# A change to a kernel

A Trainium2 kernel in raw Bass. Each change is traced through the code before it is run; then its result is given, and at the end why.

## The inputs

The reference program's inputs, by name, type and shape:

~~~text
x: float32 [32, 112, 512]
ctx_1024: float32 [32, 375, 256]
pos_1xS: int32 [1, 112]
mask_BxS_ik0: int32 [32, 112]
L0_xattn_W_mem: float32 [512, 256]
L0_xattn_W_gate: float32 [512, 1024]
L0_xattn_b_gate: float32 [512]
L0_xattn_norm_w: float32 [512]
L1_xattn_ln_in_w: float32 [512]
L1_xattn_ln_post_attn_w: float32 [512]
L1_xattn_ln_post_cross_w: float32 [512]
L1_xattn_v_qkv: float32 [512, 1536]
L1_xattn_l_qkv: float32 [512, 1536]
L1_xattn_v_dense: float32 [512, 512]
L1_xattn_l_dense: float32 [512, 512]
L1_xattn_cq_w: float32 [512, 256]
L1_xattn_ckv_w: float32 [256, 512]
L1_xattn_cdense_w: float32 [256, 512]
L1_xattn_v_gate: float32 [512, 1376]
L1_xattn_v_up: float32 [512, 1376]
L1_xattn_v_down: float32 [1376, 512]
L1_xattn_l_gate: float32 [512, 1376]
L1_xattn_l_up: float32 [512, 1376]
L1_xattn_l_down: float32 [1376, 512]
~~~

## The kernel

This version passes the check below. Parts that the changes do not touch are left out, as marked.

~~~python
from contextlib import ExitStack
import concourse.bass as bass
from concourse import mybir
F32 = mybir.dt.float32
F32R = mybir.dt.float32r
BF16 = mybir.dt.bfloat16
I32 = mybir.dt.int32
ALU = mybir.AluOpType
ACT = mybir.ActivationFunctionType
AX_X = mybir.AxisListType.X
P = 128
BATCHES, SEQ, DIM = 32, 112, 512
CTX, CDIM = 375, 256
NB = 4
GROUPS = BATCHES // NB
NT = NB * SEQ
KT = DIM // P
CT = CDIM // P
HEADS, HD = 16, 32
CHD = 16
QUADS = HEADS // 4
KC, NKC = 125, 3
CPAD = NB * CTX + 4
CEVEN = CTX + 1
# ... lines 25 to 35 left out
C_V = C_QK + 2 * KT * EXPERTS
C_CK = C_V + KT * EXPERTS
C_DENSE = C_CK + 1
C_CV = C_DENSE + KT * EXPERTS
C_CQ = C_CV + 1
C_CDENSE = C_CQ + CT
C_SPARE = C_CDENSE + KT // 2
CHUNKS = C_SPARE + 3
TILE = 512
TILES = BATCHES * SEQ // TILE + 1
TB = TILE // P
TOKENS = BATCHES * SEQ
# ... lines 48 to 60 stand in the diff
    return TILE_CHUNKS * tile + (3 * step + 4 if step < FT - 1 else TILE_CHUNKS - 1)
def f_pair(tile, n):
    return 4 + 2 * (((FT + 2) * tile + n) % 2)
class Signal:
    def __init__(self, ctx, nc, name, per_group=0, first=0):
        self.sem = ctx.enter_context(nc.semaphore(name))
        self.name, self.per_group, self.first = name, per_group, first
class Engine:
    def __init__(self, group):
        self.group, self.last, self.count = group, None, {}
    def at(self, signal, events):
        return signal.sem, self.group * signal.per_group + (signal.first + events)
    def next(self, signal):
        self.count[signal] = self.count.get(signal, 0) + 1
        self.last = signal
        return signal.sem, 1
    def own(self):
        return self.at(self.last, self.count[self.last])
# ... lines 79 to 81 left out
def split_products(pe, out, w_hi, w_lo, x_hi, x_lo, start, stop):
    first = pe.matmul(out, w_hi, x_hi, start=start, stop=False)
# ... lines 84 to 90 stand in the diff
                rope_tables, identity_in, causal_in, head_masks, mask_rows, slot_consts, before_in,
                rows, out_rows):
    with ExitStack() as ctx:
        def sb(name, shape, dt=F32):
            return ctx.enter_context(nc.sbuf_tensor(name, shape, dt))
        def signal(name, per_group=0, first=0):
            return Signal(ctx, nc, name, per_group, first)
        ps = ctx.enter_context(nc.psum_tensor("ps", [P, 8, 512], F32))
        w_raw = sb("w_raw", [P, RING, 512])
        w_hi, w_lo = sb("w_hi", [P, RING, 512], F32R), sb("w_lo", [P, RING, 512], F32R)
        v_hi, v_lo = sb("v_hi", [P, KT, NT], F32R), sb("v_lo", [P, KT, NT], F32R)
        l_hi, l_lo = sb("l_hi", [P, KT, NT], F32R), sb("l_lo", [P, KT, NT], F32R)
        m_hi, m_lo = sb("m_hi", [P, CT, CPAD], F32R), sb("m_lo", [P, CT, CPAD], F32R)
        wc_hi, wc_lo = sb("wc_hi", [P, CT, DIM], F32R), sb("wc_lo", [P, CT, DIM], F32R)
        h_hi, h_lo = sb("h_hi", [P, 2, TILE], F32R), sb("h_lo", [P, 2, TILE], F32R)
# ... lines 106 to 115 left out
        ident = sb("ident", [P, P])
        ident_b = sb("ident_b", [P, P], BF16)
        causal = sb("causal", [SEQ, NB, SEQ], BF16)
        ones_col = sb("ones_col", [P, 1])
        cos_t, sin_t = sb("cos_t", [P, SEQ]), sb("sin_t", [P, SEQ])
# ... lines 121 to 131 stand in the diff
            n = 1
            for s in shape:
                n *= s
            assert at + n <= ARENA
            flat = arena[0:parts, at:at + n]
            if len(shape) == 1:
                return flat
            names = "abcd"[:len(shape)]
            sizes = {c: s for c, s in zip(names[1:], shape[1:])}
            return flat.rearrange(f"p ({' '.join(names)}) -> p {' '.join(names)}", **sizes)
# ... lines 142 to 151 left out
        v_n = view(7168, (NB, DIM), SEQ)
        prob = view(9216, (2, HEADS, SEQ), SEQ)
# ... lines 154 to 162 stand in the diff
        act_t, act_a, act_h = view(12256, (2, TILE)), view(13280, (2, TILE)), view(14304, (2, TILE))
        f_y = view(0, (TB, DIM))
        fx_hi, fx_lo = (m[:].rearrange("p t c -> p (t c)")[:, 0:KT * TILE].rearrange("p (t c) -> p t c", t=KT)
                        for m in (m_hi, m_lo))
# ... lines 167 to 193 left out
        product = signal("product", CHUNKS, first=RING)
        scattered = signal("scattered", 16 * NB, first=16 * TB)
        dve_set, pe_set, act_set, pool_set = (signal(n) for n in (
            "dve_set", "pe_set", "act_set", "pool_set"))
        s0_done, pt0_done, am_done = (signal(n, NB) for n in ("s0_done", "pt0_done", "am_done"))
        sumsq_done, rstd_done = signal("sumsq_done", 2), signal("rstd_done", 3)
# ... lines 200 to 208 stand in the diff
                                        signal("mc_made", KT))
        tanh_gate, squared = signal("tanh_gate", KT), signal("squared", 2 * KT)
# ... lines 211 to 222 stand in the diff
        step = signal("step", DVE_STEPS)
        masks_made = signal("masks_made", 1)
# ... lines 225 to 230 left out
        res_made, normed = signal("res_made", 3 * KT), signal("normed", NORMED)
        norm_lo_even, ctx_lo_last = signal("norm_lo_even", NORMED // 2), signal("ctx_lo_last", 2)
        rotated, roped = signal("rotated", 2 * KT), signal("roped", 2 * KT)
# ... lines 234 to 244 stand in the diff
        f_turned, f_hi_made, f_lo_made = signal("f_turned"), signal("f_hi_made"), signal("f_lo_made")
# ... lines 246 to 254 stand in the diff
                  (causal_raw, causal_in),
                  (pos_i, pos.broadcast_to([SEQ, SEQ])), (mask_sb, mask_rows), (consts, slot_consts),
                  (before_sb, before_in)]
        rows_flat = rows.rearrange("t p j c -> (t p j) c")
        block = ctx.enter_context(nc.Block())
        def batch(b):
            return slice(b * SEQ, (b + 1) * SEQ)
        norm_parts = [(v_hi, v_lo, norm_v[1]), (l_hi, l_lo, norm_l[1]), (l_hi, l_lo, norm_v[2])]
        def over(signal, n=0):
            return signal.sem, GROUPS * signal.per_group + signal.first + n
# ... lines 265 to 267 left out
        def _(sp):
            for dst, src in loads:
                sp.dma_start(dst[:], src).then_inc(const_loaded.sem, 16)
            for dst, src in setups:
                sp.dma_start(dst, src).then_inc(setup_loaded.sem, 16)
            def load_tokens(group, ahead):
                sp.dma_start(tt_in[:].rearrange("p b s -> p (b s)"), mask[ahead:][group].broadcast_to([P, NT])).then_inc(
                    mask_loaded.sem, 16)
                sp.dma_start(x_in[:], x_t[ahead:][group]).then_inc(x_loaded.sem, 16)
            def load_memory(group, ahead):
                sp.dma_start(memt, mem_t[ahead:][group]).then_inc(memt_loaded.sem, 16)
                sp.dma_start(memn, mem_n[ahead:][group]).then_inc(memn_loaded.sem, 16)
            def load_chunk(c, row):
                sp.dma_start(w_raw[:, c % RING, :], row).then_inc(w_loaded[c % RING].sem, 16)
# ... lines 282 to 287 left out
            sp.wait_ge(dve_set.sem, DVE_SET)
            with sp.Fori(0, GROUPS) as g:
                e = Engine(g)
                following = sp.value_load(next_base[0:1, bass.ds(g, 1)], min_val=0, max_val=CHUNKS + TILE_CHUNKS)
                for c in range(RING, CHUNKS + RING):
                    sp.wait_ge(*e.at(w_lo_made, c - RING + 1))
                    load_chunk(c, weights[c] if c < CHUNKS else chunk_at(following, c - CHUNKS))
# ... lines 295 to 301 stand in the diff
            def load_rows(tile):
                sp.dma_start(f_x[:, tile % 2], rows[tile]).then_inc(f_x_loaded[tile % 2].sem, 16)
            load_rows(0)
            load_rows(1)
            for tile in range(TILES):
                base = sp.value_load(tile_base[0:1, tile:tile + 1], min_val=CHUNKS, max_val=CHUNKS + TILE_CHUNKS)
                for c in range(TILE_CHUNKS):
# ... lines 309 to 311 left out
                    sp.wait_ge(*over(w_lo_made, m - RING + 1))
                    load_chunk(m, chunk_at(base, c))
                    if c == 16 and 1 <= tile < TILES - 1:
                        sp.wait_ge(f_stored.sem, 16 * TB * tile)
                        load_rows(tile + 1)
            sp.wait_ge(f_stored.sem, 16 * TB * TILES)
            sp.wait_ge(mask_loaded.sem, 16 * (GROUPS + 1))
            sp.wait_ge(memn_loaded.sem, 16 * (GROUPS + 1))
        @block.gpsimd
        def _(pool):
# ... lines 322 to 335 left out
            with pool.Fori(0, GROUPS) as g:
# ... lines 337 to 345 left out
                def norm_lows(block, first=0, tiles=KT):
                    hi, lo, now = norm_parts[block]
# ... lines 348 to 358 left out
                def normalise(b):
                    pool.wait_ge(*e.at(rsum_made, b + 1))
                    for half in range(2 if b < 2 else 1):
                        now = prob[:, b % 2, 8 * half:8 * half + 8, :]
                        pool.tensor_tensor(now, now, rsum_s[:, b % 2, 8 * half:8 * half + 8].unsqueeze(
                            2).to_broadcast([SEQ, 8, SEQ]), ALU.mult).then_inc(*e.next(p_normed))
# ... lines 365 to 369 left out
                for s in range(2, NB + 1):
# ... lines 371 to 373 left out
                    pool.wait_ge(*e.at(ctx_hi_made, 2 * b + 2))
                    for lo, hi, now in ((v_lo, v_hi, ctx_v), (l_lo, l_hi, ctx_l)):
# ... lines 376 to 400 stand in the diff
                pool.wait_ge(*e.at(tok_named, 2))
                low_parts(C_CDENSE + RING)
# ... lines 403 to 433 left out
        def _(act):
# ... lines 435 to 455 left out
            def x_high(e, ahead):
                act.wait_ge(*e.at(x_loaded, 16 * (ahead + 1)))
                act.copy(v_hi[:], x_in[:]).then_inc(*e.next(x_hi_made))
# ... lines 459 to 464 left out
            with act.Fori(0, GROUPS) as g:
# ... lines 466 to 502 left out
                for t in range(KT):
                    product_of(C_GATE + t)
                    act.activation(gate_t[:, t, :], ps[:, (6 + t) % 8, 0:NT], ACT.Tanh,
                                          bias=half_b[:, t:t + 1], scale=0.5).then_inc(*e.next(tanh_gate))
# ... lines 507 to 511 left out
                def exponents(b):
                    act.wait_ge(*e.at(s_shifted, b + 1))
                    act.activation(prob[:, b % 2], prob[:, b % 2], ACT.Exp,
                                          scale=float(HD) ** -0.5).then_inc(*e.next(exp_done))
# ... lines 516 to 535 left out
                for s in range(2, NB + 2):
                    b = s - 2
                    for j in range(QUADS):
                        act.wait_ge(*e.at(pt_done, b * QUADS + j + 1))
# ... lines 540 to 557 left out
                act.wait_ge(*e.at(cv_done, 6))
                act.copy(m_hi[:, 0, 0:NB * CTX], ck[:, 0, :]).then_inc(*e.next(ck_hi_made))
# ... lines 560 to 597 stand in the diff
                for t in range(CT):
                    memory_high(e, 1, t)
# ... lines 600 to 603 left out
            def f_high_parts(end):
                for m in range(f_made[0], min(end, TILE_CHUNKS * TILES)):
                    slot = m % RING
                    act.wait_ge(*over(w_loaded[slot], 16 * (m // RING + 1)))
                    act.wait_ge(*over(product, m + 1 - RING))
                    act.copy(w_hi[:, slot, :], w_raw[:, slot, :]).then_inc(*e.next(w_hi_made))
                f_made[0] = max(f_made[0], end)
            def f_product_of(m):
                f_high_parts(m + RING)
                act.wait_ge(*over(product, m + 1))
            def f_squares(tile):
# ... lines 615 to 617 left out
                for j in range(TB):
                    act.activation(f_xn[:, j, :], f_x[:, tile % 2, j, 0:DIM], ACT.Square, scale=float(DIM) ** -0.5,
                                   accum_out=f_ss[:, tile % 2, j:j + 1]).then_inc(*e.next(f_squared))
            def f_input_high(tile):
                for t in range(KT):
                    act.wait_ge(*e.at(f_turned, KT * tile + t + 1))
                    act.activation(fx_hi[:, t, :], ps[:, f_pair(tile, t // 2) + t % 2, :], ACT.Copy,
                                   scale=norm_w[:, 3, t:t + 1]).then_inc(*e.next(f_hi_made))
# ... lines 626 to 629 left out
            for tile in range(TILES):
                for i in range(FT):
                    n = FT * tile + i
                    f_product_of(f_glu(tile, i))
                    act.activation(act_t[:, n % 2, :], ps[:, f_pair(tile, 2 + i), :], ACT.Tanh,
                                   scale=0.5).then_inc(*e.next(f_tanh))
# ... lines 636 to 644 left out
        def _(pe):
# ... lines 646 to 667 left out
            with pe.Fori(0, GROUPS) as g:
                e = Engine(g)
                def chunk(c):
                    pe.wait_ge(*e.at(w_lo_made, c + 1))
                    slot = c % RING
                    return w_hi[:, slot, :], w_lo[:, slot, :]
# ... lines 674 to 807 left out
                def key_tiles(first, end):
                    whi, wlo = chunk(C_CK)
                    for n in range(first, end):
# ... lines 811 to 813 left out
                        for k in range(CT):
                            w = slice((t * CT + k) * P, (t * CT + k + 1) * P)
                            m = slice(c * 500, (c + 1) * 500)
                            _, last = split_products(pe, ps[:, n % 4, 0:500], whi[:, w], wlo[:, w],
# ... lines 818 to 834 left out
                pe.wait_ge(*e.at(ck_made, 6))
                pe.wait_ge(*e.at(ctx_lo_made, 2 * (NB - 1)))
                pe.wait_ge(*e.at(ctx_lo_last, 1))
                for t in range(KT):
                    project(ps[:, t, 0:NT], C_DENSE + 2 * t, 0, P, KT, v_hi, v_lo, stop=False).then_inc(*e.next(product))
                    if t == 0:
                        pe.wait_ge(*e.at(ctx_lo_last, 2))
                    project(ps[:, t, 0:NT], C_DENSE + 2 * t + 1, 0, P, KT, l_hi, l_lo, start=False).then_inc(*e.next(product))
                vhi, vlo = chunk(C_CV)
                for n in range(6):
# ... lines 845 to 847 left out
                    if n == 4:
                        norm_row(3, 7)
# ... lines 850 to 856 stand in the diff
                        for k in range(CT):
                            w = slice(k * CDIM, (k + 1) * CDIM)
                            pe.matmul(out, m_hi[:, k, m], vhi[:, w], start=k == 0, stop=False)
                            pe.matmul(out, m_hi[:, k, m], vlo[:, w], start=False, stop=False)
                            last = pe.matmul(out, m_lo[:, k, m], vhi[:, w], start=False, stop=k == CT - 1)
                    last.then_inc(*e.next(cv_done))
                for t in range(CT):
                    whi, wlo = chunk(C_CQ + t)
# ... lines 865 to 941 stand in the diff
                        last = pe.transpose(ps[0:SEQ, 4 + b, t * P:(t + 1) * P], res[:, t, batch(b)], ident[:])
                        if b and t == 0:
                            last.then_inc(*e.next(product))
# ... lines 945 to 960 left out
            def f_gate_up(tile, i):
# ... lines 962 to 965 left out
                for up in range(2):
                    whi, wlo = f_chunk(f_glu(tile, i) + up)
                    for k in range(KT):
# ... lines 969 to 971 left out
                        _, last = split_products(pe, ps[:, f_pair(tile, 2 + i) + up, :], whi[:, w], wlo[:, w],
                                                 fx_hi[:, k, :], fx_lo[:, k, :], k == 0, k == KT - 1)
                    last.then_inc(*e.next(product))
            def f_project_down(tile, i):
                n = FT * tile + i
                whi, wlo = f_chunk(f_down(tile, i))
# ... lines 978 to 980 left out
                for j in range(TB):
                    c = slice(j * P, (j + 1) * P)
                    _, last = split_products(pe, ps[:, j, :], h_hi[:, n % 2, c], h_lo[:, n % 2, c], whi, wlo,
# ... lines 984 to 1001 left out
        def _(dve):
# ... lines 1003 to 1066 left out
            def low(out, source, high, signal, by=None):
                dve.tensor_tensor(out, source, high.bitcast(F32), ALU.subtract).then_inc(*(by or e).next(signal))
# ... lines 1069 to 1078 left out
            with dve.Fori(0, GROUPS) as g:
# ... lines 1080 to 1224 left out
                for s in range(NB + 3):
                    if s < NB:
                        dve.wait_ge(*e.at(s_done, s + 1))
                        now = ps[0:SEQ, 0:4, 0:NT].rearrange("p m (j s) -> p m j s", j=4)
# ... lines 1229 to 1238 left out
                    if 2 <= s - 1 < NB:
                        u = (s - 1) % 2
                        dve.wait_ge(*e.at(rsum_made, s))
                        dve.tensor_tensor(
                            prob[:, u, 8:, :], prob[:, u, 8:, :],
                            rsum_s[:, u, 8:].unsqueeze(2).to_broadcast([SEQ, 8, SEQ]),
                            ALU.mult).then_inc(*e.next(p_normed_late))
                    if s >= 3:
# ... lines 1247 to 1250 left out
                        now = ps[:, 6 + b % 2, 0:NT].rearrange("p (t s) -> p t s", t=KT)
                        for out, mask_of in ((ctx_v, is_v), (ctx_l, is_l)):
                            dve.tensor_tensor(out[:, b % 2], now,
                                                     mask_of[:, b, :].unsqueeze(1).to_broadcast([P, KT, SEQ]),
                                                     ALU.mult).then_inc(*e.next(ctx_split))
                    if s < NB:
                        dve.wait_ge(*e.at(exp_done, s + 1))
                        dve.tensor_reduce(rsum_s[:, s % 2, :], prob[:, s % 2], AX_X, ALU.add).then_inc(*e.next(step))
                        dve.wait_ge(*e.own())
                        dve.reciprocal(rsum_s[:, s % 2, :], rsum_s[:, s % 2, :]).then_inc(*e.next(rsum_made))
                b = NB - 1
                dve.wait_ge(*e.at(ctx_hi_made, 2 * b + 1))
                low(v_lo[:, :, batch(b)], ctx_v[:, b % 2], v_hi[:, :, batch(b)], ctx_lo_last)
                dve.wait_ge(*e.at(ctx_hi_made, 2 * b + 2))
                low(l_lo[:, :, batch(b)], ctx_l[:, b % 2], l_hi[:, :, batch(b)], ctx_lo_last)
# ... lines 1266 to 1272 stand in the diff
                    if n == 4:
# ... lines 1274 to 1320 stand in the diff
                    else:
                        dve.wait_ge(*e.at(cdense_even, t // 2 + 1))
# ... lines 1323 to 1337 left out
            def f_norm(tile):
                dve.wait_ge(*e.at(f_powered, tile + 1))
                for j in range(TB):
                    dve.tensor_scalar(f_xn[:, j, :], f_x[:, tile % 2, j, 0:DIM], f_rstd[:, tile % 2, j:j + 1], None,
                                      ALU.mult).then_inc(*e.next(f_normed))
# ... lines 1343 to 1360 left out
            for tile in range(TILES):
                for i in range(FT):
                    n, s = FT * tile + i, (FT * tile + i) % 2
                    bank = f_pair(tile, 2 + i)
# ... lines 1365 to 1380 left out
def kernel(**inputs):
# ... lines 1382 to 1428 left out
    before = np.zeros((SEQ, SEQ + BATCHES), np.float32)
    before[:, 0:SEQ] = np.triu(np.ones((SEQ, SEQ), np.float32))
    before[0:BATCHES, SEQ:] = np.triu(np.ones((BATCHES, BATCHES), np.float32), 1)
    angle = np.outer(np.arange(SEQ, dtype=np.float32),
                     np.float32(1) / np.float32(10000) ** (np.arange(0, HD, 2, dtype=np.float32) / np.float32(HD)))
    cos, sin = np.cos(angle), np.sin(angle)
    tables = np.stack([np.tile(np.concatenate([cos, cos], 1), (1, P // HD)),
# ... lines 1436 to 1443 stand in the diff
        "mem_t": mem.reshape(GROUPS, NB * CTX, CT, P).transpose(0, 3, 2, 1),
        "mem_n": mem.reshape(GROUPS, NB * NKC, KC, CDIM).transpose(0, 2, 1, 3),
# ... lines 1446 to 1472 left out
~~~

## The check

Each version is built for the chip and then run in the instruction-level simulator with its race detector on. The run must end, and the outputs must be finite and agree with the reference within bounds. A version can fail by a data race, a semaphore race, a deadlock, NaN or inf, wrong values, a read of memory that it has not written, or a refusal by the build. The simulator fills memory that was never written with NaN and refuses most reads of bytes that still belong to an earlier tile.

## Change 1, to the kernel above

~~~diff
--- before.py
+++ after.py
@@ -48,13 +48,16 @@
 ROW = DIM + 4
 TILE_CHUNKS = 3 * FT
 C_MLP = GROUPS * CHUNKS
-LAG = 3
+LAG = 2
+PAIRS = NB * HEADS // 2
+BLOCKS = 2 * CT
+BLOCK = PAIRS // BLOCKS
 RING = 7
 assert CHUNKS % RING == 0
 CV_BANKS = (4, 5, 2, 3, 4, 5)
 PE_SET, ACT_SET, DVE_SET, POOL_SET = CT + 3, KT + CT + 4, 47, 2
 NORMED = 3 * KT
-DVE_STEPS = 132
+DVE_STEPS = 70
 def f_glu(tile, step):
     return TILE_CHUNKS * tile + (3 * step - 1 if step else 0)
 def f_down(tile, step):
@@ -84,7 +87,10 @@
     pe.matmul(out, w_hi, x_lo, start=False, stop=False)
     return first, pe.matmul(out, w_lo, x_hi, start=False, stop=stop)
 def cross_unit(u):
-    return u // (2 * NB), u // 2 % NB, u % 2
+    t, b, quad = u // (4 * NB), u // 4 % NB, u // 2 % 2
+    return t, b, quad, u % 2
+def cross_block(n):
+    return n // 2, 2 * (n % 2), 6 + n % 2
 def cross_bank(u):
     return 2 - 2 * (u % 2)
 def build_xattn(nc, x_t, mem_t, mem_n, weights, w_gate_mem, w_mem, b_gate, norms, pos, mask,
@@ -121,11 +127,11 @@
         norm_w = sb("norm_w", [P, 4, KT])
         norm_w00, norm_w01 = sb("norm_w00", [P, KT]), sb("norm_w01", [P, KT])
         gate_b, half_b = sb("gate_b", [P, KT]), sb("half_b", [P, KT])
-        head_mask = sb("head_mask", [P, P // CHD + P // HD])
-        cmask, smask = head_mask[:, 0:P // CHD], head_mask[:, P // CHD:]
+        head_mask = sb("head_mask", [P, 2 + P // HD])
+        cmask, smask = head_mask[:, 0:2], head_mask[:, 2:]
         max0, sum0, rsum0 = (sb(n, [SEQ, NB]) for n in ("max0", "sum0", "rsum0"))
         max_s, rsum_s = sb("max_s", [SEQ, HEADS]), sb("rsum_s", [SEQ, 2, HEADS])
-        max_c, sum_c, rsum_c = (sb(n, [SEQ, 4, 2]) for n in ("max_c", "sum_c", "rsum_c"))
+        max_c, rsum_c = sb("max_c", [SEQ, 4, 2]), sb("rsum_c", [SEQ, 4, 4])
         ARENA = 16384
         arena = sb("arena", [P, ARENA])
         def view(at, shape, parts=P):
@@ -154,9 +160,10 @@
         prob_t = view(12800, (HEADS, SEQ), SEQ)
         ctx_v, ctx_l = view(14592, (2, KT, SEQ)), view(15488, (2, KT, SEQ))
         ck = view(0, (CT, NB * CTX))
-        cv = view(3000, (NB * NKC, HEADS // 2, 4 * CHD), KC)
+        cv = view(3000, (NB * NKC, HEADS, 2 * CHD), KC)
         cp = view(9144, (4, 2, CTX), SEQ)
-        cpt = view(12144, (2, 2, NKC * SEQ), KC)
+        cpt = view(12144, (4, 2, NKC * SEQ), KC)
+        co_raw, co_tok = view(14832, (2, NT)), view(14832 + 2 * NT, (2, 2 * P), SEQ)
         tok = view(14136, (NB, ROW))
         f_x = view(6080, (2, TB, ROW))
         f_xn = view(6080 + 2 * TB * ROW, (TB, TILE))
@@ -200,9 +207,9 @@
         s_done, pt_done = signal("s_done", NB), signal("pt_done", NB * QUADS)
         ctx_done = signal("ctx_done", NB)
         ck_done, cv_done = signal("ck_done", 5), signal("cv_done", 6)
-        PAIRS = NB * HEADS // 2
         cs_done, cpt_done = signal("cs_done", PAIRS), signal("cpt_done", PAIRS)
-        co_done, cdense_even = signal("co_done", CT), signal("cdense_even", KT // 2)
+        cquad_done, cdense_even = signal("cquad_done", PAIRS // 2), signal("cdense_even", KT // 2)
+        co_turned, cn_turned = signal("co_turned", BLOCKS), signal("cn_turned", BLOCKS)
         x_hi_made, m_hi_made, u_hi_made = (signal("x_hi_made", 1), signal("m_hi_made", CT),
                                            signal("u_hi_made", CT))
         p0_made, am_hi_made, mc_made = (signal("p0_made", NB), signal("am_hi_made", NB),
@@ -211,12 +218,10 @@
         norm_hi_made, ctx_hi_made = signal("norm_hi_made", NORMED), signal("ctx_hi_made", 2 * NB)
         v_made, exp_done, pt_made = (signal("v_made", NB), signal("exp_done", NB),
                                      signal("pt_made", NB * QUADS))
-        ck_made, ck_hi_made, cq_hi_made = (signal("ck_made", 6), signal("ck_hi_made", CT),
-                                           signal("cq_hi_made", CT))
-        cexp_done, cpt_made = signal("cexp_done", 2 * PAIRS), signal("cpt_made", PAIRS)
-        quad0_hi_made = signal("quad0_hi_made", 4)
-        cpt_odd_made = signal("cpt_odd_made", PAIRS // 2)
-        cctx_hi_made = signal("cctx_hi_made", CT)
+        ck_made, ck_hi_made, cq_hi_made = (signal("ck_made", 6), signal("ck_hi_made", 1),
+                                           signal("cq_hi_made", 2 * CT))
+        cexp_done, cpt_act = signal("cexp_done", PAIRS), signal("cpt_act", PAIRS)
+        co_copied, cctx_hi_made = signal("co_copied", BLOCKS), signal("cctx_hi_made", BLOCKS)
         tok_done = signal("tok_done", NB)
         tok_even, tok_odd = signal("tok_even", NB // 2, first=1), signal("tok_odd", NB // 2, first=1)
         tok_named = signal("tok_named", 2)
@@ -234,11 +239,10 @@
         p_normed_late = signal("p_normed_late", NB - 2)
         kb_made, s_shifted, rsum_made, ctx_split = (signal("kb_made", NB), signal("s_shifted", NB),
                                                     signal("rsum_made", NB), signal("ctx_split", 2 * NB))
-        cv_made, ck_lo_made, cq_lo_made = (signal("cv_made", 12), signal("ck_lo_made", 1),
-                                           signal("cq_lo_made", CT))
-        quad0_made, cmax_made, cp_normed = (signal("quad0_made", 2), signal("cmax_made", PAIRS),
-                                            signal("cp_normed", PAIRS))
-        cctx_lo_made = signal("cctx_lo_made", CT)
+        cv_made, ck_lo_made, cq_lo_made = (signal("cv_made", 6), signal("ck_lo_made", 1),
+                                           signal("cq_lo_made", 2 * CT))
+        cmax_made, cpt_dve = signal("cmax_made", PAIRS), signal("cpt_dve", PAIRS)
+        cn_made, cctx_lo_made = signal("cn_made", BLOCKS), signal("cctx_lo_made", BLOCKS)
         f_x_loaded = [signal(f"f_x_loaded{i}") for i in range(2)]
         f_squared, f_mean, f_powered, f_normed = (signal(n) for n in (
             "f_squared", "f_mean", "f_powered", "f_normed"))
@@ -246,9 +250,9 @@
         f_tanh, f_act, f_glu_made, f_h_hi, f_h_lo = (signal(n) for n in (
             "f_tanh", "f_act", "f_glu_made", "f_h_hi", "f_h_lo"))
         f_down_done, f_y_made, f_stored = signal("f_down_done"), signal("f_y_made"), signal("f_stored")
-        powered, czero_set, quad_made = (signal("powered", 3), signal("czero_set", 1),
-                                         signal("quad_made", QUADS - 1))
-        norm_lo_odd, ck_lo_late = signal("norm_lo_odd", NORMED // 2), signal("ck_lo_late", 1)
+        powered, cone_set = signal("powered", 3), signal("cone_set", 1)
+        norm_lo_odd = signal("norm_lo_odd", NORMED // 2)
+        ck_hi_late, ck_lo_late = signal("ck_hi_late", 1), signal("ck_lo_late", 1)
         p_normed, ctx_lo_made = signal("p_normed", NB + 2), signal("ctx_lo_made", 2 * (NB - 1))
         loads = [(ident, identity_in), (norm_w, norms), (gate_b, b_gate), (head_mask, head_masks)]
         setups = [(wm_raw, w_mem), (wg_raw, w_gate_mem), (table_sb, rope_tables),
@@ -295,7 +299,7 @@
                     if c == C_CV:
                         sp.wait_ge(*e.at(res_made, KT))
                         load_tokens(g, 1)
-                sp.wait_ge(*e.at(co_done, CT))
+                sp.wait_ge(*e.at(cquad_done, PAIRS // 2))
                 load_memory(g, 1)
             e = Engine(0)
             sp.wait_ge(*over(scattered))
@@ -376,25 +380,17 @@
                         pool.tensor_tensor(lo[:, :, batch(b)], now[:, b % 2], hi[:, :, batch(b)].bitcast(F32),
                                                   ALU.subtract).then_inc(*e.next(ctx_lo_made))
                 low_parts(C_CV)
-                pool.memset(cv[:, :, :, CHD:3 * CHD], 0.0).then_inc(*e.next(czero_set))
+                pool.memset(cv[:, :, :, CHD:2 * CHD], 1.0).then_inc(*e.next(cone_set))
                 low_parts(C_CQ + CT)
                 power(2)
                 norm_lows(2)
                 low_parts(C_CDENSE)
-                pool.wait_ge(*e.at(cq_lo_made, CT))
-                for q in range(1, QUADS):
-                    if q >= 2:
-                        pool.wait_ge(*e.at(cs_done, 2 * NB * (q - 1)))
-                    for out, part in zip(((v_hi, v_lo), (l_hi, l_lo))[q % 2], (h_hi, h_lo)):
-                        last = pool.tensor_tensor(
-                            out[:], part[:, q // 2, 0:NT].bitcast(F32).unsqueeze(1).to_broadcast([P, 4, NT]),
-                            cmask[:, 4 * (q % 2):4 * (q % 2) + 4].unsqueeze(2).to_broadcast([P, 4, NT]), ALU.mult)
-                        if part is h_lo:
-                            last.then_inc(*e.next(quad_made))
-                    if q == 1:
-                        pool.wait_ge(*e.at(ck_hi_made, CT))
-                        pool.tensor_tensor(m_lo[:, 1, 0:NB * CTX], ck[:, 1, :],
-                                                  m_hi[:, 1, 0:NB * CTX].bitcast(F32), ALU.subtract).then_inc(*e.next(ck_lo_late))
+                pool.wait_ge(*e.at(ck_made, 6))
+                pool.wait_ge(*e.at(cv_done, 6))
+                pool.tensor_tensor(m_hi[:, 1, 0:NB * CTX], ck[:, 1, :], ones_col[:].to_broadcast([P, NB * CTX]), ALU.mult).then_inc(*e.next(ck_hi_late))
+                pool.wait_ge(*e.own())
+                pool.tensor_tensor(m_lo[:, 1, 0:NB * CTX], ck[:, 1, :],
+                                          m_hi[:, 1, 0:NB * CTX].bitcast(F32), ALU.subtract).then_inc(*e.next(ck_lo_late))
                 low_parts(C_CDENSE + RING - 1)
                 pool.wait_ge(*e.at(tok_even, NB // 2))
                 pool.wait_ge(*e.at(tok_odd, NB // 2))
@@ -560,38 +556,44 @@
                 high_parts(C_CQ + RING)
                 for t in range(CT):
                     act.wait_ge(*e.at(product, C_CQ + t + 1))
-                    act.activation(h_hi[:, t, 0:NT], ps[:, t, 0:NT], ACT.Copy,
-                                   scale=float(CHD) ** -0.5).then_inc(*e.next(cq_hi_made))
-                    if t == 0:
-                        act.wait_ge(*e.at(cq_hi_made, 1))
-                        for i in range(4):
-                            act.activation(v_hi[:, i, :], h_hi[:, 0, 0:NT].bitcast(F32), ACT.Copy,
-                                           scale=cmask[:, i:i + 1]).then_inc(*e.next(quad0_hi_made))
-                act.copy(m_hi[:, 1, 0:NB * CTX], ck[:, 1, :]).then_inc(*e.next(ck_hi_made))
+                    for parity in range(2):
+                        act.activation(v_hi[:, 2 * t + parity, :], ps[:, 6 + t, 0:NT], ACT.Copy,
+                                       scale=cmask[:, parity:parity + 1]).then_inc(*e.next(cq_hi_made))
                 high_parts(C_CDENSE + RING - 2)
-                def cross_high(t):
-                    act.wait_ge(*e.at(co_done, t + 1))
-                    act.copy(v_hi[:, t, :], ps[:, 6 + t, 0:NT]).then_inc(*e.next(cctx_hi_made))
+                def block_copy(n):
+                    act.wait_ge(*e.at(cquad_done, (n + 1) * BLOCK // 2))
+                    if n >= 2:
+                        act.wait_ge(*e.at(co_turned, n - 1))
+                    act.copy(co_raw[:, n % 2, :], ps[:, 6 + n % 2, 0:NT]).then_inc(*e.next(co_copied))
+                def block_high(n):
+                    t, b, bank = cross_block(n)
+                    act.wait_ge(*e.at(cn_turned, n + 1))
+                    act.copy(l_hi[:, t, b * SEQ:(b + 2) * SEQ], ps[:, bank, 0:2 * SEQ]).then_inc(*e.next(cctx_hi_made))
                 for s in range(PAIRS + LAG):
                     if s >= LAG:
                         u = s - LAG
                         act.wait_ge(*e.at(cpt_done, u + 1))
-                        heads = 1 if u % 2 else 2
-                        act.copy(cpt[:, u % 2, 0:heads], ps[0:KC, 4:4 + heads, 0:NKC * SEQ]).then_inc(*e.next(cpt_made))
+                        if u >= 4:
+                            act.wait_ge(*e.at(cquad_done, (u - 4) // 2 + 1))
+                        act.copy(cpt[:, u % 4, 1], ps[0:KC, 5, 0:NKC * SEQ]).then_inc(*e.next(cpt_act))
                     if s < PAIRS:
                         act.wait_ge(*e.at(cmax_made, s + 1))
                         if s >= 4:
                             act.wait_ge(*e.at(cpt_done, s - 3))
                         for i in range(2):
-                            act.activation(cp[:, s % 4, i, :], ps[0:SEQ, cross_bank(s) + i, 0:CTX], ACT.Exp,
-                                           bias=max_c[:, s % 4, i:i + 1],
-                                           accum_out=sum_c[:, s % 4, i:i + 1]).then_inc(*e.next(cexp_done))
-                    if s == 6 * NB + 3:
-                        cross_high(0)
-                cross_high(1)
+                            last = act.activation(cp[:, s % 4, i, :], ps[0:SEQ, cross_bank(s) + i, 0:CTX], ACT.Exp,
+                                                  bias=max_c[:, s % 4, i:i + 1])
+                        last.then_inc(*e.next(cexp_done))
+                    n, at = divmod(s - LAG, BLOCK)
+                    if n >= 1 and at == 0:
+                        block_copy(n - 1)
+                    if n >= 1 and at == 4:
+                        block_high(n - 1)
+                block_copy(BLOCKS - 1)
+                x_high(e, 1)
+                block_high(BLOCKS - 1)
                 for t in range(KT // 2):
                     product_of(C_CDENSE + t)
-                x_high(e, 1)
                 for b in range(0, NB, 2):
                     act.wait_ge(*e.at(tok_done, b + 1))
                     act.copy(tok[0:SEQ, b, 0:DIM], ps[0:SEQ, 4 + b, 0:DIM]).then_inc(*e.next(tok_even))
@@ -850,7 +852,7 @@
                     if n == 2:
                         pe.wait_ge(*e.at(res_made, 2 * KT))
                     if n >= 4:
-                        pe.wait_ge(*e.at(cv_made, 2 * (n - 3)))
+                        pe.wait_ge(*e.at(cv_made, n - 3))
                     for i in range(2):
                         m = slice((2 * n + i) * KC, (2 * n + i + 1) * KC)
                         out = ps[0:KC, CV_BANKS[n], i * CDIM:(i + 1) * CDIM]
@@ -865,77 +867,97 @@
                     for k in range(KT):
                         norm_ready(2, k)
                         w = slice(k * P, (k + 1) * P)
-                        first, last = split_products(pe, ps[:, t, 0:NT], whi[:, w], wlo[:, w], l_hi[:, k, :],
+                        first, last = split_products(pe, ps[:, 6 + t, 0:NT], whi[:, w], wlo[:, w], l_hi[:, k, :],
                                                      l_lo[:, k, :], k == 0, k == KT - 1)
                         if t == 0 and k == 0:
                             first.then_inc(*e.next(product))
                     last.then_inc(*e.next(product))
                 pe.wait_ge(*e.at(ck_lo_made, 1))
-                def quad(u):
-                    q = cross_unit(u)[0]
-                    return ((v_hi, v_lo), (l_hi, l_lo))[q % 2]
                 def unit_scores(u):
-                    q, b, pair = cross_unit(u)
-                    if u < 2:
-                        pe.wait_ge(*e.at(quad0_made, u + 1))
-                        pe.wait_ge(*e.at(quad0_hi_made, 2 * (u + 1)))
-                    if u == 1:
-                        pe.wait_ge(*e.at(cq_lo_made, CT))
+                    t, b, quad, parity = cross_unit(u)
+                    if u < 2 or u == PAIRS // 2:
+                        need = u + 1 if u < 2 else 2 * CT
+                        pe.wait_ge(*e.at(cq_hi_made, need))
+                        pe.wait_ge(*e.at(cq_lo_made, need))
                     if u == PAIRS // 2:
                         pe.wait_ge(*e.at(ck_lo_late, 1))
-                    if u and u % (2 * NB) == 0:
-                        pe.wait_ge(*e.at(quad_made, q))
                     if u >= 2:
-                        pe.wait_ge(*e.at(cexp_done, 2 * (u - 1)))
+                        pe.wait_ge(*e.at(cexp_done, u - 1))
                     m = slice(b * CTX, b * CTX + CEVEN)
-                    for i in range(2):
-                        hi, lo = (part[:, 2 * pair + i, batch(b)] for part in quad(u))
-                        _, last = split_products(pe, ps[0:SEQ, cross_bank(u) + i, 0:CEVEN], hi, lo,
-                                                 m_hi[:, q // 2, m], m_lo[:, q // 2, m], True, True)
+                    for n, (q, k) in enumerate(((v_hi, m_hi), (v_hi, m_lo), (v_lo, m_hi))):
+                        for i in range(2):
+                            r = slice(64 * quad + 32 * i, 64 * quad + 32 * i + 32)
+                            last = pe.matmul(ps[0:SEQ, cross_bank(u) + i, 0:CEVEN], q[r, 2 * t + parity, batch(b)],
+                                             k[r, t, m], start=n == 0, stop=n == 2)
                     last.then_inc(*e.next(cs_done))
                 def unit_transposes(u):
-                    pe.wait_ge(*e.at(cp_normed, u + 1))
+                    pe.wait_ge(*e.at(cexp_done, u + 1))
                     if u:
-                        pe.wait_ge(*e.at(cpt_made, u))
-                    if u and u % 2 == 0:
-                        pe.wait_ge(*e.at(cpt_odd_made, u // 2))
+                        pe.wait_ge(*e.at(cpt_act, u))
+                        pe.wait_ge(*e.at(cpt_dve, u))
                     for i in range(2):
                         for c in range(NKC):
                             last = pe.transpose(ps[0:KC, 4 + i, c * SEQ:(c + 1) * SEQ],
                                                 cp[:, u % 4, i, c * KC:(c + 1) * KC], ident[0:SEQ, 0:SEQ])
                     last.then_inc(*e.next(cpt_done))
-                def unit_context(u):
-                    q, b, pair = cross_unit(u)
-                    pe.wait_ge(*e.at(cpt_made, u + 1))
-                    if u % 2:
-                        pe.wait_ge(*e.at(cpt_odd_made, u // 2 + 1))
-                    if u == 0:
-                        pe.wait_ge(*e.at(cv_made, 12))
-                    r = 64 * (q % 2) + 32 * pair
-                    for i in range(2):
-                        for c in range(NKC):
-                            last = pe.matmul(ps[r:r + 32, 6 + q // 2, batch(b)],
-                                             cv[:, b * NKC + c, 2 * q + pair, 32 * i:32 * i + 32],
-                                             cpt[:, u % 2, i, c * SEQ:(c + 1) * SEQ],
-                                             start=i + c == 0, stop=i == 1 and c == NKC - 1)
-                    if u % (PAIRS // 2) == PAIRS // 2 - 1:
-                        last.then_inc(*e.next(co_done))
+                def quad_context(n):
+                    t, b, quad, _ = cross_unit(2 * n)
+                    pe.wait_ge(*e.at(cpt_act, 2 * n + 2))
+                    pe.wait_ge(*e.at(cpt_dve, 2 * n + 2))
+                    if n == 0:
+                        pe.wait_ge(*e.at(cv_made, 6))
+                    block, j = divmod(n, 4)
+                    if block == 1 and j == 0:
+                        pe.wait_ge(*e.at(cq_hi_made, 2 * CT))
+                        pe.wait_ge(*e.at(cq_lo_made, 2 * CT))
+                    if block >= 2 and j == 0:
+                        pe.wait_ge(*e.at(cctx_lo_made, block - 1))
+                    for c in range(NKC):
+                        for parity in range(2):
+                            for i in range(2):
+                                a = 2 * i + parity
+                                last = pe.matmul(ps[32 * a:32 * a + 32, 6 + block % 2, batch(j)],
+                                                 cv[:, b * NKC + c, 8 * t + 4 * quad + a, :],
+                                                 cpt[:, (2 * n + parity) % 4, i, c * SEQ:(c + 1) * SEQ],
+                                                 start=c == 0, stop=c == NKC - 1)
+                    last.then_inc(*e.next(cquad_done))
+                def block_turn(n):
+                    pe.wait_ge(*e.at(co_copied, n + 1))
+                    for j in range(4):
+                        last = pe.transpose(ps[0:SEQ, 6 + n % 2, j * P:(j + 1) * P], co_raw[:, n % 2, batch(j)], ident[:])
+                    last.then_inc(*e.next(co_turned))
+                def block_back(n):
+                    pe.wait_ge(*e.at(cn_made, n + 1))
+                    for b in range(2):
+                        last = pe.transpose(ps[:, 6 + n % 2, batch(b)], co_tok[:, n % 2, b * P:(b + 1) * P],
+                                            ident[0:SEQ, 0:SEQ])
+                    last.then_inc(*e.next(cn_turned))
+                def cross_dense(k):
+                    for t in range(KT):
+                        whi, wlo = chunk(C_CDENSE + t // 2)
+                        w = slice(((t % 2) * CT + k) * P, ((t % 2) * CT + k + 1) * P)
+                        _, last = split_products(pe, ps[:, t, 0:NT], whi[:, w], wlo[:, w], l_hi[:, k, :],
+                                                 l_lo[:, k, :], k == 0, k == CT - 1)
+                        if k == CT - 1:
+                            last.then_inc(*e.next(product if t % 2 else cdense_even))
                 for s in range(PAIRS + LAG + 1):
                     if s < PAIRS:
                         unit_scores(s)
                     if LAG <= s < PAIRS + LAG:
                         unit_transposes(s - LAG)
-                    if s > LAG:
-                        unit_context(s - LAG - 1)
-                for k in range(CT):
-                    pe.wait_ge(*e.at(cctx_lo_made, k + 1))
-                    for t in range(KT):
-                        whi, wlo = chunk(C_CDENSE + t // 2)
-                        w = slice(((t % 2) * CT + k) * P, ((t % 2) * CT + k + 1) * P)
-                        _, last = split_products(pe, ps[:, t, 0:NT], whi[:, w], wlo[:, w], v_hi[:, k, :],
-                                                 v_lo[:, k, :], k == 0, k == CT - 1)
-                        if k == CT - 1:
-                            last.then_inc(*e.next(product if t % 2 else cdense_even))
+                    if s > LAG and (s - LAG) % 2 == 0:
+                        quad_context((s - LAG) // 2 - 1)
+                    n, at = divmod(s - LAG, BLOCK)
+                    if n >= 1 and at == 1:
+                        block_turn(n - 1)
+                    if n >= 1 and at == 3:
+                        block_back(n - 1)
+                pe.wait_ge(*e.at(cctx_lo_made, BLOCKS // 2))
+                cross_dense(0)
+                block_turn(BLOCKS - 1)
+                block_back(BLOCKS - 1)
+                pe.wait_ge(*e.at(cctx_lo_made, BLOCKS))
+                cross_dense(1)
                 pe.wait_ge(*e.at(res_made, 3 * KT))
                 for b in range(NB):
                     for t in range(KT):
@@ -1266,7 +1288,7 @@
                 for t in range(KT):
                     dve.wait_ge(*e.at(product, C_DENSE + 2 * t + 2))
                     residual(2, t)
-                dve.wait_ge(*e.at(czero_set, 1))
+                dve.wait_ge(*e.at(cone_set, 1))
                 for n in range(6):
                     if n == 2:
                         mean(2)
@@ -1274,47 +1296,52 @@
                         dve.wait_ge(*e.at(rstd_done, 3))
                         norm_tiles(2, res, norm_w[:, 2, :], ps[:, 7, 0:NT])
                     dve.wait_ge(*e.at(cv_done, n + 1))
-                    now = ps[0:KC, CV_BANKS[n], :].rearrange("p (i h d) -> p i h d", i=2, h=HEADS // 2)
-                    for odd in range(2):
-                        dve.tensor_copy(cv[:, 2 * n:2 * n + 2, :, 3 * CHD * odd:3 * CHD * odd + CHD],
-                                               now[:, :, :, CHD * odd:CHD * odd + CHD]).then_inc(*e.next(cv_made))
+                    now = ps[0:KC, CV_BANKS[n], :].rearrange("p (i h d) -> p i h d", i=2, h=HEADS)
+                    dve.tensor_copy(cv[:, 2 * n:2 * n + 2, :, 0:CHD], now).then_inc(*e.next(cv_made))
                 dve.wait_ge(*e.at(ck_hi_made, 1))
                 low(m_lo[:, 0, 0:NB * CTX], ck[:, 0, :], m_hi[:, 0, 0:NB * CTX], ck_lo_made)
-                def query_low(t):
-                    dve.wait_ge(*e.at(cq_hi_made, t + 1))
-                    dve.scalar_tensor_tensor(h_lo[:, t, 0:NT], ps[:, t, 0:NT], float(CHD) ** -0.5,
-                                             h_hi[:, t, 0:NT].bitcast(F32), ALU.mult, ALU.subtract).then_inc(
-                                                 *e.next(cq_lo_made))
-                query_low(0)
-                dve.wait_ge(*e.own())
-                for i in range(4):
-                    dve.tensor_scalar(v_lo[:, i, :], h_lo[:, 0, 0:NT].bitcast(F32), cmask[:, i:i + 1], None,
-                                      ALU.mult).then_inc(*e.next(quad0_made if i % 2 else step))
-                query_low(1)
-                def cross_low(t):
-                    dve.wait_ge(*e.at(cctx_hi_made, t + 1))
-                    low(v_lo[:, t, :], ps[:, 6 + t, 0:NT], v_hi[:, t, :], cctx_lo_made)
+                for t in range(CT):
+                    for parity in range(2):
+                        n = 2 * t + parity
+                        dve.wait_ge(*e.at(cq_hi_made, 2 * t + 2))
+                        dve.scalar_tensor_tensor(v_lo[:, n, :], ps[:, 6 + t, 0:NT], cmask[:, parity:parity + 1],
+                                                 v_hi[:, n, :].bitcast(F32), ALU.mult, ALU.subtract).then_inc(
+                                                     *e.next(cq_lo_made))
+                def block_norm(n):
+                    dve.wait_ge(*e.at(co_turned, n + 1))
+                    if n >= 2:
+                        dve.wait_ge(*e.at(cn_turned, n - 1))
+                    now = ps[0:SEQ, 6 + n % 2, :].rearrange("p (j a d) -> p j a d", j=4, a=4)
+                    dve.reciprocal(rsum_c[:], now[:, :, :, CHD]).then_inc(*e.next(step))
+                    dve.wait_ge(*e.own())
+                    dve.tensor_tensor(co_tok[:, n % 2, :].rearrange("p (j a d) -> p j a d", j=4, a=4),
+                                      now[:, :, :, 0:CHD], rsum_c[:].unsqueeze(3).to_broadcast([SEQ, 4, 4, CHD]),
+                                      ALU.mult).then_inc(*e.next(cn_made))
+                def block_low(n):
+                    t, b, bank = cross_block(n)
+                    dve.wait_ge(*e.at(cctx_hi_made, n + 1))
+                    now = slice(b * SEQ, (b + 2) * SEQ)
+                    low(l_lo[:, t, now], ps[:, bank, 0:2 * SEQ], l_hi[:, t, now], cctx_lo_made)
                 for s in range(PAIRS + LAG):
                     if s < PAIRS:
                         dve.wait_ge(*e.at(cs_done, s + 1))
                         if s >= 4:
-                            dve.wait_ge(*e.at(cexp_done, 2 * (s - 3)))
+                            dve.wait_ge(*e.at(cexp_done, s - 3))
                         dve.tensor_reduce(max_c[:, s % 4, :], ps[0:SEQ, cross_bank(s):cross_bank(s) + 2, 0:CTX],
                                           AX_X, ALU.max, negate=True).then_inc(*e.next(cmax_made))
-                    if s >= LAG and (s - LAG) % 2:
-                        dve.wait_ge(*e.at(cpt_done, s - LAG + 1))
-                        dve.tensor_copy(cpt[:, 1, 1], ps[0:KC, 5, 0:NKC * SEQ]).then_inc(*e.next(cpt_odd_made))
-                    if 1 <= s <= PAIRS:
-                        u = (s - 1) % 4
-                        dve.wait_ge(*e.at(cexp_done, 2 * s))
-                        dve.reciprocal(rsum_c[:, u, :], sum_c[:, u, :]).then_inc(*e.next(step))
-                        dve.wait_ge(*e.own())
-                        for i in range(2):
-                            dve.tensor_scalar(cp[:, u, i, :], cp[:, u, i, :], rsum_c[:, u, i:i + 1], None,
-                                              ALU.mult).then_inc(*e.next(cp_normed if i else step))
-                    if s == 6 * NB + 4:
-                        cross_low(0)
-                cross_low(1)
+                    if s >= LAG:
+                        u = s - LAG
+                        dve.wait_ge(*e.at(cpt_done, u + 1))
+                        if u >= 4:
+                            dve.wait_ge(*e.at(cquad_done, (u - 4) // 2 + 1))
+                        dve.tensor_copy(cpt[:, u % 4, 0], ps[0:KC, 4, 0:NKC * SEQ]).then_inc(*e.next(cpt_dve))
+                    n, at = divmod(s - LAG, BLOCK)
+                    if n >= 1 and at == 2:
+                        block_norm(n - 1)
+                    if n >= 1 and at == 5:
+                        block_low(n - 1)
+                block_norm(BLOCKS - 1)
+                block_low(BLOCKS - 1)
                 for t in range(KT):
                     if t % 2:
                         dve.wait_ge(*e.at(product, C_CDENSE + t // 2 + 1))
@@ -1436,8 +1463,9 @@
                        np.tile(np.concatenate([-sin, sin], 1), (1, P // HD))], 1).astype(np.float32)
     after = np.triu(np.full((SEQ, SEQ), MASKED, np.float32), 1)
     causal = np.repeat(after[:, None, :], NB, 1)
-    head_masks = np.concatenate([np.equal.outer(np.arange(P) // width, np.arange(P // width))
-                                 for width in (CHD, HD)], 1).astype(np.float32)
+    parity = np.equal.outer(np.arange(P) // CHD % 2, np.arange(2)) * float(CHD) ** -0.5
+    head_masks = np.concatenate([parity, np.equal.outer(np.arange(P) // HD, np.arange(P // HD))],
+                                1).astype(np.float32)
     x, mem = a["x"], a["ctx_1024"]
     arrays = {
         "x_t": x.reshape(GROUPS, NT, KT, P).transpose(0, 3, 2, 1),
~~~

### Trace

1. Hunks in order.
 - Constants: `LAG` 2, `PAIRS` = 4*16//2 = 32, `BLOCKS` 4, `BLOCK` 8, `DVE_STEPS` 70.
 - `cross_unit` remapped; `cross_block` new.
 - `head_mask` has 6 columns; `sum_c` is gone; `rsum_c` is [SEQ,4,4].
 - Arena: `cv` becomes 12x16x32, `cpt` gets 4 slots, `co_raw` and `co_tok` are new.
 - Signals replaced; SP waits for `cquad_done`.
 - Pool: ones memset, `m_hi[:, 1]` and `m_lo[:, 1]`; the quad masking is removed.
 - ACT: masked queries, half of each `cpt`, block copies, earlier `x_high`.
 - PE: queries in banks 6 and 7, 32-row scores, quad contexts, block transposes, split dense.
 - DVE: `cv` copy, low queries, normalisation moved after the context.
 - Host: parity mask carrying the scale.

2. Arena sums in elements. `cv` 3000+6144 = 9144, exactly where `cp` starts. `cp` 9144+3000 = 12144. `cpt` 4*2*336 = 2688 ends at 14832. `co_raw` 896 ends at 15728. `co_tok` 512 ends at 16240, below 16384. `tok` spans 14136 to 16200 and now overlaps three cross buffers. The printed `tok` copies wait for `tok_done`, whose transposes follow `res_made` 3*KT, after all cross work. The writer of the four name columns behind `tok_named` is left out, so that part stays open.

3. Older tenants include `prob_t` (12800 to 14592) and `ctx_v`, `ctx_l` (14592 to 16384). Before the cross phase PE waits `ctx_lo_made` and `ctx_lo_last` 2, so all readers of the split contexts are done, and `prob_t` was read by earlier PE matmuls. Writes of `cpt` and `co_raw` follow later PE increments. Closed for these.

4. Step count: the old cross phase used 2 (quad 0) + 32 reciprocals + 32 first halves = 66. The new one uses 4. 132-66+4 = 70, which matches. `cv_made` 6, `cq_hi_made` 4, `cexp_done` 32, `cquad_done` 16 and the block signals 4 match their loops.

5. Head mapping. Unit u has t=u//16, b=u//4%4, quad=u//2%2, parity=u%2. Row slice 64*quad+32*i holds two 16-row heads; the mask keeps one, scaled by 0.25. Head = 8t+4*quad+2i+parity, which is the `cv` index `8 * t + 4 * quad + a`. Context n has j=n%4 = 2*(b%2)+quad. After the turn each row is (j,a,32), with column 16 the sum from the ones. `co_tok[:, n % 2, b * P:(b + 1) * P]` then reads quad, a, d in channel order. `cross_block` puts blocks 0,1 in t=0 and 2,3 in t=1. The values agree.

6. Scores on row tiles 0/32/64/96: is that legal? The Trainium skill's TensorE page allows tile positions at those four starts, taken from the operands. Different row tiles of one tiling mode must not write one bank and quadrant together: i=0 and i=1 go to banks `cross_bank(u) + i`. The next unit on the same bank is u+2, behind `cexp_done` u+1, so reads finish first. Each bank holds one group, started at n==0.

7. Context accumulation interleaves four groups in one bank, a=0..3, at 32-partition quadrants. The Trainium skill's PSUM page says `first_mm` clears bits per bank and written quadrant, so the groups do not disturb each other. The next j clears bits only, not earlier columns' data. Closed.

8. Queries in banks 6 and 7. Bank 7 held the `norm_row(3,7)` result, read by `norm_tiles`; PE t=0 passes `norm_ready(2, k)` for k=0..3, after those reads, before t=1 writes bank 7. One printed reader of bank 6, `ctx_split`, is far earlier. ACT reads bank 6 twice; DVE waits `cq_hi_made` 2t+2, so the two engines never share a bank. Context n=0 writes bank 6 after u=1 waited both counts at 2. Block 1 waits both at 4 before bank 7.

9. Banks 2,3 for u=0 and 4,5 for the transposes: last readers are the `cv` copies. DVE issues `cq_lo_made` after them and its queue is FIFO; the PE wait covers them. Banks 0,1 for u=1: cv n=2 waited `res_made` 2*KT. Closed.

10. Pipeline, trip s=4. PE: scores 4 need exp 2; transposes 2 need exp 2 and both copies of unit 1; context 0 needs copies of units 0,1, made in trips 2 and 3. Middle, s=10: context 3 makes `cquad_done` 4; ACT copies block 0 at the end of its trip 10. PE turns at 11, DVE norms at 12, PE turns back at 13, ACT high at 14, DVE low at 15. Context 8 at s=20 wants `cctx_lo_made` 1, made at 15; context 12 at s=28 wants 2, made at 23. Last: s=34 issues context 15 after copies from trip 33. Block 3 then runs copy, turn, norm, back, high, low with each producer already issued. No cycle.

11. Slot reuse. `cpt[:, u % 4]` with u=4 waits `cquad_done` 1, which consumed units 0 and 1; u=6 waits 2. `cp` waits `cpt_done` s-3. `max_c` waits `cexp_done` s-3, and the single increment sits on the second exponential of a FIFO engine. `co_raw` n=2 waits `co_turned` 1; `co_tok` n=2 waits `cn_turned` 1. `rsum_c` has one copy: `block_low(n-1)` waits on a chain through `cn_made` before `block_norm(n)`. Its reciprocal is followed by `e.own()`. Closed.

12. Bank 6+n%2 through a block: contexts, ACT copy, turn after `co_copied`, DVE read, back after `cn_made`, ACT then DVE read, and contexts of n+2 after `cctx_lo_made`. Every handover has a wait.

13. Pool operands: `ck` and `ones_col` are SBUF. `m_hi[:, 1]` is overwritten after `cv_done` 6, when PE has finished reading the memory. The subtraction follows `e.own()`. PE at u=16 waits `ck_lo_late`. The writer of `ones_col` is left out; the pool waits follow PE work that comes after set-up. The ones memset covers columns 16..31 and DVE waits `cone_set`; PE waits `cv_made` 6.

14. `x_high(e, 1)` moved earlier, writing `v_hi`. ACT has just waited `cquad_done` 16 in `block_copy(3)`, and all scores precede that on PE. The dense step now reads `l_hi`, `l_lo`, so `v_hi` is free. `load_memory` after 16 contexts leaves no `cv` reader.

15. `cross_dense(0)` opens groups in banks 0..3 after all exponentials; the block 3 transposes use bank 7 only; `cross_dense(1)` accumulates with start False. Increments of `product` and `cdense_even` remain two each. The tok transposes into banks 4..7 follow `res_made`, after `block_low(3)`.

16. DVE `tensor_tensor` in `block_norm` has one PSUM input and three free dims, (j,a) mergeable; element sizes are 4 bytes. The new PSUM reads are fp32. No illegal operand shows.

17. Weighing: no fault is found in the printed lines. The riskiest new access is block transposition in the context bank; it is closed by `pe.wait_ge(*e.at(cctx_lo_made, block - 1))` and `co_copied`. The residual risk is the unseen writer of the `tok` name columns, now overlapping `cpt`, `co_raw` and `co_tok`. The forecast is a pass.

Verdict before the run: it passes the check (chance of passing: 77 in 100).

### Result

The version passed the check. It also gave the right result on a Trainium2 chip.

## Why change 1 passed

A near version failed with a data race:

~~~text
PsumBankConflict: PSUM bank conflict (core 0): DVE READ(ps) and the earlier Activation READ(ps) both use PSUM bank 6, partitions 0-31, and nothing orders them: the earlier instruction is Activation instruction #141 and engine DVE is only synchronized with Activation instructions through #140.
Prior Instruction I-4050 : ACT Activation out=[dt.float32r@v_hi_set+448:[[1792, 128], [1, 448]]] in=[dt.float32@ps_set+3072:[[4096, 128], [1, 448]], 0, dt.float32@head_mask_set+1:[[6, 128], [1, 1]], 0] func=ActivationFunctionType.Copy  update:S[cq_hi_made]++1
[cut]
~~~

From that version to this one:

~~~diff
--- before.py
+++ after.py
@@ -164,5 +164,5 @@
         cp = view(9144, (4, 2, CTX), SEQ)
         cpt = view(12144, (4, 2, NKC * SEQ), KC)
-        co_raw, co_tok = view(0, (2, NT)), view(2 * NT, (2, 2 * P), SEQ)
+        co_raw, co_tok = view(14832, (2, NT)), view(14832 + 2 * NT, (2, 2 * P), SEQ)
         tok = view(14136, (NB, ROW))
         f_x = view(6080, (2, TB, ROW))
@@ -388,5 +388,5 @@
                 pool.wait_ge(*e.at(ck_made, 6))
                 pool.wait_ge(*e.at(cv_done, 6))
-                pool.tensor_copy(m_hi[:, 1, 0:NB * CTX], ck[:, 1, :]).then_inc(*e.next(ck_hi_late))
+                pool.tensor_tensor(m_hi[:, 1, 0:NB * CTX], ck[:, 1, :], ones_col[:].to_broadcast([P, NB * CTX]), ALU.mult).then_inc(*e.next(ck_hi_late))
                 pool.wait_ge(*e.own())
                 pool.tensor_tensor(m_lo[:, 1, 0:NB * CTX], ck[:, 1, :],
@@ -1304,5 +1304,5 @@
                     for parity in range(2):
                         n = 2 * t + parity
-                        dve.wait_ge(*e.at(cq_hi_made, n + 1))
+                        dve.wait_ge(*e.at(cq_hi_made, 2 * t + 2))
                         dve.scalar_tensor_tensor(v_lo[:, n, :], ps[:, 6 + t, 0:NT], cmask[:, parity:parity + 1],
                                                  v_hi[:, n, :].bitcast(F32), ALU.mult, ALU.subtract).then_inc(
~~~

The easiest place to break is the masked query in bank 6. ACT reads `ps[:, 6 + t, 0:NT]` twice, once per parity, and DVE then reads the same bank for the low part. `dve.wait_ge(*e.at(cq_hi_made, 2 * t + 2))` holds DVE until both reads are done: count 2 for t=0 and 4 for t=1. While DVE reads bank 6, ACT can only be on bank 7.

The near version waited for `n + 1`. At n=0 that is count 1, so the second ACT read was unordered. The message fits: its prior instruction writes `v_hi_set+448` with `head_mask_set+1`, which is t=0, parity 1, and DVE was synchronized only through #140. The DVE instruction is cut, but it is likely the n=0 `scalar_tensor_tensor`. The other two differences touch no PSUM operand.

The deciding rule is the Trainium skill's PSUM page: two engines on one bank and quadrant collide, reads against reads included. The message enforces the same rule. The near version on a chip: not run.

The trace in hindsight. The forecast was right. Step 8 decided it: it saw that ACT reads bank 6 twice and closed the risk with the wait at 2t+2, the very line the near version lacked. Step 17 ranked another access as riskiest. Recounted: steps 132-66+4 = 70, `cpt` ends at 14832, `co_tok` at 16240, `cquad_done` reaches 16.

Step 2 left the writer of the name columns of `tok` open, and step 13 the writer of `ones_col`; step 8 leaned on the left-out body of `norm_ready`. The simulator pass settles these for the checker, and the chip run gave the right result.

To carry over. When one engine reads a PSUM bank several times before another engine reads the same bank and quadrant, check that the second engine's wait covers every one of those reads, directly or through a chain, not only the one that made its own operand.
